# A change to a kernel

A Trainium2 kernel in raw Bass. Each change is traced through the code before it is run; then its result is given, and at the end why.

## The inputs

From the reference program:

~~~python
kernel_name = 'mk_macaron_d1_jaxref_r4_e87e2b'
~~~

The reference program's inputs, by name, type and shape:

~~~text
L0_attn_x: float32 [16, 512, 256]
L0_attn_Wq: float32 [256, 1024]
L0_attn_bq: float32 [1024]
L0_attn_Wkv: float32 [256, 2048]
L0_attn_bkv: float32 [2048]
L0_attn_Wo: float32 [1024, 256]
L0_attn_bo: float32 [256]
L0_ffn_slot_query: float32 [1, 16, 256]
L0_ffn_d_Wq: float32 [256, 256]
L0_ffn_d_Wk: float32 [256, 256]
L0_ffn_d_Wv: float32 [256, 256]
L0_ffn_d_Wo: float32 [256, 256]
L0_ffn_d_bq: float32 [256]
L0_ffn_d_bk: float32 [256]
L0_ffn_d_bv: float32 [256]
L0_ffn_d_bo: float32 [256]
L0_ffn_c_Wq: float32 [256, 256]
L0_ffn_c_Wk: float32 [256, 256]
L0_ffn_c_Wv: float32 [256, 256]
L0_ffn_c_Wo: float32 [256, 256]
L0_ffn_c_bq: float32 [256]
L0_ffn_c_bk: float32 [256]
L0_ffn_c_bv: float32 [256]
L0_ffn_c_bo: float32 [256]
L0_ffn_e_ln_g: float32 [16, 256]
L0_ffn_e_ln_b: float32 [16, 256]
L0_ffn_e_W1: float32 [16, 256, 1024]
L0_ffn_e_b1: float32 [16, 1024]
L0_ffn_e_Wg: float32 [16, 256, 1024]
L0_ffn_e_bg: float32 [16, 1024]
L0_ffn_e_W2: float32 [16, 1024, 256]
L0_ffn_e_b2: float32 [16, 256]
~~~

## The kernel

This version passes the check below. Parts that the changes do not touch are left out, as marked.

~~~python
from contextlib import ExitStack
import numpy as np
import concourse.bass as bass
from concourse import mybir
F32 = mybir.dt.float32
F32R = mybir.dt.float32r
BF16 = mybir.dt.bfloat16
ALU = mybir.AluOpType
ACT = mybir.ActivationFunctionType
AX = mybir.AxisListType
P = 128
B, S, D = 16, 512, 256
TT = S // P
DC = D // P
FH, FDH = 16, 16
NS = 16
HS = FH * NS
HPC = P // FDH
NE, F = 16, 1024
FK = F // P
AH, ADH = 16, 64
AW = AH * ADH
PAIRS = AH // 2
QUAD = 32
# ... lines 25 to 27 left out
    def __init__(self, sem, per, credit=0):
        self.sem, self.per, self.credit = sem, per, credit
    def at(self, j, n):
        assert n + self.credit >= 1 or not isinstance(j, int) or j * self.per + n + self.credit >= 1
        return j * self.per + (n + self.credit)
# ... lines 33 to 35 left out
def bcast(ap, axis, n):
    shape = list(ap.shape)
    return ap.unsqueeze(axis).broadcast_to(shape[:axis] + [n] + shape[axis:])
# ... lines 39 to 44 left out
        sb = lambda n, sh: s.enter_context(nc.sbuf_tensor(n, sh, F32))
        wq, wkT = sb("su_wq", [P, DC, D]), sb("su_wkT", [P, DC, D])
        sqT, bq, bk = sb("su_sqT", [P, DC, NS]), sb("su_bq", [P, DC]), sb("su_bk", [P, DC])
# ... lines 48 to 117 left out
    body(0, first=True)
# ... lines 119 to 123 left out
    for w, src, bias, bsrc, at in ((ring.w1, io["e_W1"], ring.b1, io["e_b1"], w_in[0]), (ring.wg, io["e_Wg"], ring.bg, io["e_bg"], w_in[1])):
# ... lines 125 to 128 left out
def dispatch_phase(nc, io, g, sem, f, x_dram, at_all, ring, w_in):
# ... lines 130 to 133 left out
    NB = 4
# ... lines 135 to 137 left out
    score_mm, max_s, bias_s, exp_s, recip_s, p_s = (
        c("score_mm", DC, DC), c("max", DC), c("bias", DC), c("exp", DC, DC), c("recip", 1), c("p", DC))
    pt_mm, pt_s, at_mm, at_s = c("pt_mm", 2, 4), c("pt", 2, 2), c("at_mm", 1, NB), c("at", 1, 2)
    with ExitStack() as s:
        sb = lambda nm, sh: s.enter_context(nc.sbuf_tensor(name(nm), sh, F32))
        pb = lambda nm, sh: s.enter_context(nc.psum_tensor(name(nm), sh, F32))
        xin, xn = sb("b_x", [P, 2, TT, D]), sb("b_xn", [P, NB, TT, D])
# ... lines 145 to 147 left out
        nmax, ebias, sums, rinv = (sb(x, [P, DC]) for x in ("b_nmax", "b_ebias", "b_sums", "b_rinv"))
        prob, probT = sb("b_prob", [P, 2, DC, S]), sb("b_probT", [P, TT, HS])
        ps_xt, ps_s = pb("ps_xt", [P, DC, S]), pb("ps_s", [P, DC, S])
        ps_pt, ps_at = pb("ps_pt", [P, TT, HS]), pb("ps_at", [P, 2, DC, HS])
# ... lines 152 to 227 left out
            def transpose_x(v):
                pe.wait_ge(xn_s.sem, xn_s.at(v.u, TT))
                pe.wait_ge(xt_s.sem, xt_s.at(v.u, 0))
                for c in range(DC):
                    for i in range(TT):
                        last = nc.tensor.transpose(ps_xt[:, c, i * P:(i + 1) * P],
                                                   xn[:, v.i, i, c * P:(c + 1) * P], g.ident[:])
                    last.then_inc(xt_mm.sem, 1)
            def scores(v):
                pe.wait_ge(xt_s.sem, xt_s.at(v.u, DC))
                pe.wait_ge(exp_s.sem, exp_s.at(v.u, 0))
                for m in range(DC):
                    for c in range(DC):
                        last = nc.tensor.matmul(ps_s[:, m, :], g.G[:, c, m * P:(m + 1) * P], xnT[:, c, :],
                                                start=(c == 0), stop=(c == DC - 1))
                    last.then_inc(score_mm.sem, 1)
# ... lines 244 to 283 left out
            def exps(v, m):
                act.wait_ge(pt_mm.sem, pt_mm.at(v.u, -2))
                act.wait_ge(bias_s.sem, bias_s.at(v.u, m + 1))
                nc.scalar.activation(prob[:, v.par, m, :], ps_s[:, m, :], ACT.Exp, bias=ebias[:, m:m + 1],
                                     accum_out=sums[:, m:m + 1]).then_inc(exp_s.sem, 1)
# ... lines 289 to 308 left out
    one = lambda x: sem(n(x))
    c = lambda x, per: Count(sem(n(x)), per)
    NP = NE // 2
    R = 2 * QUAD
    tab_in, padded, rows_s, v_mm, v_s, o_mm, o_s = (one(x) for x in ("tab", "pad", "rows", "v_mm", "v", "o_mm", "o"))
# ... lines 314 to 316 left out
    ugT_mm, ugT_s, y_mm, y_s, yT_mm, on_s = c("ugT_mm", 1), c("ugT", 1), c("y_mm", 1), c("y", 1), c("yT_mm", 1), c("on", 1)
    kv_mm, kv_s, bk_s = one("kv_mm"), one("kv"), one("bk")
    with ExitStack() as s:
        sb = lambda nm, sh: s.enter_context(nc.sbuf_tensor(name(nm), sh, F32))
        pb = lambda nm, sh: s.enter_context(nc.psum_tensor(name(nm), sh, F32))
        sq, bo = sb("t_sq", [P, 2, D]), sb("t_bo", [P, D])
        gT, bT, b2T = (sb(x, [P, DC, NE]) for x in ("t_gT", "t_bT", "t_b2T"))
        cwk, cwv = sb("t_cwk", [P, DC, D]), sb("t_cwv", [P, DC, D])
        bk, bv, bk4 = sb("t_bk", [P, DC]), sb("t_bv", [P, DC]), sb("t_bk4", [P, DC])
# ... lines 326 to 330 left out
        oT, onT = sb("t_oT", [P, DC, NE, B]), sb("t_onT", [P, DC, NE, B])
# ... lines 332 to 542 left out
def combine_phase(nc, io, g, sem, f, x_dram, out_dram, kT, vT):
# ... lines 544 to 546 left out
    W, NB = 2, 4
    NK = 2 * B // NB
    tab_in, half_s = sem(n("tab")), sem(n("half"))
# ... lines 550 to 553 left out
    xt_mm, xt_s, s_mm, s1_s, o_mm, pt_s = (c(x, 1, 1) for x in ("xt_mm", "xt", "s_mm", "s1", "o_mm", "pt"))
    nm_s, nmr_s = c("nm", 1), c("nmr", 1)
    max_s, sub_s, exp_s, sum_s, rec_s, p_s, xb_s = (c(x, 1) for x in ("max", "sub", "exp", "sum", "rec", "p", "xb"))
    pt_mm, o_s = c("pt_mm", 1, 2), c("o", 1, NB)
# ... lines 558 to 561 left out
    with ExitStack() as s:
        sb = lambda nm, sh: s.enter_context(nc.sbuf_tensor(name(nm), sh, F32))
        pb = lambda nm, sh: s.enter_context(nc.psum_tensor(name(nm), sh, F32))
        bq, bo, boh = sb("t_bq", [P, DC, P]), sb("t_bo", [P, W, D]), sb("t_boh", [P, W, D])
        xin, xb, xo = sb("b_x", [P, NB, W, D]), sb("b_xb", [P, NB, W, D]), sb("b_xo", [P, 2, W, D])
# ... lines 567 to 571 left out
        s1, prob = sb("b_s1", [P, W, HS]), sb("b_prob", [P, 2, W, HS])
# ... lines 573 to 575 left out
        ps_s, ps_pt, ps_o = pb("ps_s", [P, W, HS]), pb("ps_pt", [P, DC, W * P]), pb("ps_o", [P, 2, W, D])
# ... lines 577 to 579 left out
        def _(sp):
# ... lines 581 to 608 left out
        def _(dve):
# ... lines 610 to 633 left out
            def result(v):
                dve.wait_ge(o_mm.sem, o_mm.at(v.u, 1))
                dve.wait_ge(xb_s.sem, xb_s.at(v.u, 1))
                dve.wait_ge(out_s[v.p].sem, out_s[v.p].at(v.j, 0))
                nc.vector.scalar_tensor_tensor(xo[:, v.p], ps_o[:, v.p], 0.5, xb[:, v.i], ALU.mult, ALU.add)\
                    .then_inc(o_s.sem, 1)
# ... lines 640 to 655 left out
        def _(pool):
            pool.wait_ge(half_s, 1)
            def blocks(v):
# ... lines 659 to 681 left out
        def _(pe):
# ... lines 683 to 705 left out
            def transpose_x(v):
                pe.wait_ge(xn_s.sem, xn_s.at(v.u, W))
                pe.wait_ge(xt_s.sem, xt_s.at(v.u, 0))
                for ch in range(DC):
                    for i in range(W):
                        last = nc.tensor.transpose(ps_xt[:, ch, i * P:(i + 1) * P], xn[:, i, ch * P:(ch + 1) * P], g.ident[:])
                last.then_inc(xt_mm.sem, 1)
            def scores(v):
                pe.wait_ge(xt_s.sem, xt_s.at(v.u, 1))
                pe.wait_ge(g_s.sem, g_s.at(v.j, 1))
                pe.wait_ge(s1_s.sem, s1_s.at(v.u, 0))
                for i in range(W):
                    for ch in range(DC):
                        last = nc.tensor.matmul(ps_s[:, i, :], xnT[:, ch, i * P:(i + 1) * P], G[:, v.jp, ch, :],
                                                start=(ch == 0), stop=(ch == DC - 1))
                last.then_inc(s_mm.sem, 1)
# ... lines 722 to 762 left out
        def _(act):
# ... lines 764 to 774 left out
            def values(v):
                act.wait_ge(gu_mm.sem, gu_mm.at(v.j, 2))
                nc.scalar.copy(U[:, v.jp], ps_u[:]).then_inc(g_s.sem, 1)
# ... lines 778 to 784 left out
            def exps(v):
                act.wait_ge(sub_s.sem, sub_s.at(v.u, 1))
                act.wait_ge(pt_mm.sem, pt_mm.at(v.u, -1))
                nc.scalar.activation(prob[:, v.p], s1[:], ACT.Exp).then_inc(exp_s.sem, 1)
            def copy_p(v):
                act.wait_ge(pt_mm.sem, pt_mm.at(v.u, 1))
                act.wait_ge(o_mm.sem, o_mm.at(v.u, 0))
                nc.scalar.copy(pT[:], ps_pt[:]).then_inc(pt_s.sem, 1)
            def body(k, first=False, last=False):
                for i in range(NB):
# ... lines 795 to 803 left out
                    else:
# ... lines 805 to 809 left out
                        exps(unit(k, i))
# ... lines 811 to 818 left out
def attention_phase(nc, io, g, sem, x_dram, out_dram, ffn_sems):
    NP = PAIRS
    WIDTH = [S - kb * P for kb in range(TT)]
    OFF = {}
    TURNS = (None, ((0, 1), (0, 3)), ((0, 2), (1, 2)), ((1, 1), (1, 3)), ((0, 0),), ((1, 0),))
    at = 0
    for turn in TURNS[1:]:
        for hk in turn:
# ... lines 827 to 845 stand in the diff
    PLACE = [slice(o, o + (qt + 1) * P) for qt, o in enumerate((0, 128, 384, 768))]
    def need(eng, cnt, j, value):
        if isinstance(j, int) and j * cnt.per + value + cnt.credit <= 0:
            return
        eng.wait_ge(cnt.sem, cnt.at(j, value))
    def need_held(eng, cnt, j, value):
        if isinstance(j, int) and j * cnt.per + value + cnt.credit <= 0:
            return
        hold(g, eng, cnt.sem, cnt.at(j, value))
    class Slot:
        def __init__(self, j, p, first, last):
            self.j, self.p, self.first, self.last = j, p, first, last
# ... lines 858 to 865 stand in the diff
                slot(Slot(j, p, False, False))
            for p in range(LEAD):
                slot(Slot(j + 1, p, False, False))
        for p in range(LEAD, NP + LEAD):
            slot(Slot(B - 1, p, False, True))
    with ExitStack() as s:
        sb = lambda nm, sh, dt=F32: s.enter_context(nc.sbuf_tensor(n(nm), sh, dt))
        pb = lambda nm, sh: s.enter_context(nc.psum_tensor(n(nm), sh, F32))
        w_parts = {w: [sb(f"w{w}_{x}", [P, 2048], F32R) for x in ("hi", "lo")] for w in ("q", "k", "v", "o")}
# ... lines 875 to 897 stand in the diff
        block = s.enter_context(nc.Block())
        def products(ps, lhs, rhs):
            terms = [(a, b, ch) for a, b in ((0, 0), (0, 1), (1, 0)) for ch in range(len(lhs[0]))]
            for i, (a, b, ch) in enumerate(terms):
                last = nc.tensor.matmul(ps, lhs[a][ch], rhs[b][ch], start=(i == 0), stop=(i == len(terms) - 1))
            return last
        @block.sync
        def _(sp):
            tiles = lambda dram, j: dram[j].rearrange("(i p) d -> p i d", p=P)
            sp.dma_start(xin[:], tiles(x_dram, 0)).then_inc(x_in.sem, 16)
            def weights(i, w):
                sp.dma_start(w_stage[i].rearrange("p (c n) -> p c n", c=PAIRS if w == "o" else DC),
                             io["a_W" + w].rearrange("(c p) n -> p c n", p=P)).then_inc(w_in[i], 16)
# ... lines 911 to 941 stand in the diff
                if p == NP + OUT0 - 1:
                    need_held(sp, xo_s, j, NP)
                    sp.dma_start(tiles(out_dram, j), xout[:]).then_inc(out_s.sem, 16)
            program(sp, slot)
            sp.wait_ge(out_s.sem, out_s.at(B - 1, 16))
# ... lines 947 to 962 stand in the diff
                nc.gpsimd.tensor_tensor(xres[:, i, :], xres[:, i, :], bo[:], ALU.add).then_inc(xb_s.sem, 1)
# ... lines 964 to 978 stand in the diff
            dve.sem_inc(xo_s.sem, 1)
            def weight_low(i):
                dve.wait_ge(w_hi, i + 1)
                hi, lo = w_parts["qkvo"[i]]
                nc.vector.tensor_tensor(lo[:], w_stage[i], hi[:].bitcast(F32), ALU.subtract).then_inc(w_lo, 1)
            def moments(j):
                dve.wait_ge(x_in.sem, x_in.at(j, 16))
                layernorm_stats(nc, g, dve, xin, stats, mv, TT, stats_s, mom_s, j)
            def normalise(j):
                dve.wait_ge(rstd_s.sem, rstd_s.at(j, 1))
                for i in range(TT):
                    nc.vector.tensor_scalar(xin[:, i, :], xin[:, i, :], mv[:, i, 0:1], rstd[:, i:i + 1],
                                            ALU.subtract, ALU.mult).then_inc(xn_s.sem, 1)
# ... lines 992 to 1006 stand in the diff
                dve.wait_ge(wo_mm.sem, wo_mm.at(j, w + 1))
                if grp % 4 == 0:
                    dve.wait_ge(xb_s.sem, xb_s.at(j, TT * (w // NP + 1)))
# ... lines 1010 to 1044 stand in the diff
                nc.vector.tensor_tensor(oT[1][:, at[0], at[1], :], on[:], oT[0][:, at[0], at[1], :].bitcast(F32), ALU.subtract)\
# ... lines 1046 to 1083 stand in the diff
            normalise(0)
            dve.wait_ge(tab_in, 16 * 7)
            nc.vector.tensor_scalar(bqs[:], bq[:], ADH ** -0.5, None, ALU.mult).then_inc(bqs_s, 1)
# ... lines 1087 to 1092 stand in the diff
            act.sem_inc(out_s.sem, 16)
            def weight_high(i):
                act.wait_ge(w_in[i], 16)
                nc.scalar.copy(w_parts["qkvo"[i]][0][:], w_stage[i]).then_inc(w_hi, 1)
# ... lines 1097 to 1168 stand in the diff
            for i in range(2, 4):
                weight_high(i)
            act.wait_ge(bqs_s, 1)
            program(act, slot)
        @block.tensor
# ... lines 1174 to 1303 stand in the diff
    def __init__(self, sb):
        self.w1, self.wg = sb("w1", [P, 2, 2, DC, F]), sb("wg", [P, 2, 2, DC, F])
        self.w2 = sb("w2", [P, 2, 2, FK, D])
# ... lines 1307 to 1309 left out
def macaron_block(nc, io):
    sems = ExitStack()
    with sems, ExitStack() as s:
# ... lines 1313 to 1317 left out
        sb = lambda nm, sh: s.enter_context(nc.sbuf_tensor("sh_" + nm, sh, F32))
        g = Shared()
        g.ident, g.blkmask = sb("ident", [P, P]), sb("blkmask", [P, P])
        g.mhalf = sb("mhalf", [P, TT])
        g.G, g.cb = sb("G", [P, DC, HS]), sb("cb", [P, DC])
        g.wv_pad, g.bv_pad = sb("wv_pad", [P, DC, FH, QUAD]), sb("bv_pad", [P, 4])
        g.wo_pad = sb("wo_pad", [P, 4, D])
# ... lines 1325 to 1329 left out
        with nc.Block() as block:
            @block.gpsimd
            def _(pool):
# ... lines 1333 to 1335 left out
        def ffn(f, src, dst):
            with ExitStack() as t:
                kT = t.enter_context(nc.sbuf_tensor(f"ffn{f}_kT", [P, DC, NS, B], F32))
                vT = t.enter_context(nc.sbuf_tensor(f"ffn{f}_vT", [P, DC, NS, B], F32))
                with ExitStack() as u:
                    at_all = u.enter_context(nc.sbuf_tensor(f"ffn{f}_at", [P, DC, HS, B], F32))
                    ring = ExpertRing(lambda n, sh: u.enter_context(nc.sbuf_tensor(f"ffn{f}_{n}", sh, F32)))
                    w_in = [[sem(f"ex_{w}_in{i}") for i in range(2)] for w in ("w1", "wg", "w2")]
# ... lines 1344 to 1350 left out
def _rotary_order():
    half = ADH // 2
    return np.concatenate([np.arange(0, 16), half + np.arange(0, 16), np.arange(16, 32), half + np.arange(16, 32)])
def _rotary_tables():
    inv = (np.float32(1.0) / np.float32(10000.0) ** (np.arange(0, ADH, 2, dtype=np.float32) / np.float32(ADH))).astype(np.float32)
# ... lines 1356 to 1358 left out
    cos, sin = np.cos(ang)[:, freq].T, np.sin(ang)[:, freq].T * sign[:, None]
    return (np.ascontiguousarray(np.tile(t, (2, 1)).astype(np.float32)) for t in (cos, sin))
def kernel(**inputs):
# ... lines 1362 to 1365 left out
    cols = lambda v: np.ascontiguousarray(v.reshape(-1, P).T)
    rows = lambda v: np.ascontiguousarray(np.broadcast_to(v, (P,) + v.shape))
    byexp = lambda v: np.ascontiguousarray(v.reshape(NE, DC, P).transpose(2, 1, 0))
    pairs = lambda v: np.ascontiguousarray(np.broadcast_to(v[:, None, :], (NE, QUAD, F)).reshape(NE // 2, 2 * QUAD, F))
    order = _rotary_order()
    perm = lambda v: np.ascontiguousarray(v.reshape(-1, AH, ADH)[:, :, order].reshape(v.shape))
    cos, sin = _rotary_tables()
    bv_pad = np.zeros((4, 4, QUAD), np.float32)
    bv_pad[:, :, :FDH] = a["d_bv"].reshape(4, 4, FDH)
    wk, wv = a["a_Wkv"][:, :AW], a["a_Wkv"][:, AW:]
# ... lines 1376 to 1395 left out
    io = {k: nc.dram_tensor("in_" + k, v.shape, mybir.dt.from_np(v.dtype), kind="ExternalInput").ap() for k, v in arrays.items()}
# ... lines 1397 to 1400 left out
~~~

## The check

Each version is built for the chip and then run in the instruction-level simulator with its race detector on. The run must end, and the outputs must be finite and agree with the reference within bounds. A version can fail by a data race, a semaphore race, a deadlock, NaN or inf, wrong values, a read of memory that it has not written, or a refusal by the build. The simulator fills memory that was never written with NaN and refuses most reads of bytes that still belong to an earlier tile.

## Change 1, to the kernel above

~~~diff
--- before.py
+++ after.py
@@ -827,19 +827,20 @@
             OFF[hk] = at
             at += WIDTH[hk[1]]
     FULL = sum(WIDTH)
-    X_LOAD, X_STATS, X_TURN, XRES, OUT0, LEAD = 4, 5, 6, 1, 4, 4
+    X_LOAD, X_TURN, XRES, OUT0, LEAD = 4, 5, 1, 4, 4
+    UNITS = (((3, 0),), ((2, 0),), ((1, 0), (0, 2 * P)))
     n = lambda x: f"att_{x}"
     c = lambda x, per, credit=0: Count(sem(n(x)), per, credit)
     one = lambda x: sem(n(x))
-    tab_in, w_hi, w_lo, bqs_s = (one(x) for x in ("tab", "w_hi", "w_lo", "bqs"))
+    tab_in, w_hi, w_lo, bqs_s, bo_mm, bo_s = (one(x) for x in ("tab", "w_hi", "w_lo", "bqs", "bo_mm", "bo"))
     w_in = [one(f"w{w}_in") for w in "qkvo"]
     x_in, xres_in, out_s = c("x_in", 16), c("xres_in", 16), c("out", 16, 16)
     stats_s, mom_s, veps_s, rstd_s, xn_s = c("stats", TT), c("moments", TT), c("veps", 1), c("rstd", 1), c("xn", TT)
     xt_mm, xhi_s, xlo_s = c("xt_mm", DC), c("xhi", DC), c("xlo", DC)
-    z_mm, z_s, swap_s, sin_s, sum_s, hi_s, lo_s = (
-        [c(f"{x}_{w}", per * NP) for w in "qk"]
-        for x, per in (("z_mm", 1), ("z", 1), ("swap", 128), ("sin", 1), ("sum", 1), ("hi", 1), ("lo", 1)))
-    s_mm, mask_s, max_s, exp_s, rec_s = c("s_mm", 4 * NP), c("mask", 4 * NP), c("max", 4 * NP), c("exp", 8 * NP), c("rec", NP)
+    z_mm, z_s, sin_s, sum_s, hi_s, lo_s = ([c(f"{x}_{w}", NP) for w in "qk"] for x in ("z_mm", "z", "sin", "sum", "hi", "lo"))
+    swap_s = c("swap", 128 * NP)
+    s_mm, mask_s, max_s, exp_s = c("s_mm", 3 * NP), c("mask", 3 * NP), c("max", 4 * NP), c("exp", 8 * NP)
+    inv_s, rec_s = c("inv", NP), c("rec", NP)
     pt_mm, pta_s, ptv_s, pv_mm = c("pt_mm", 6 * NP), c("pta", 4 * NP), c("ptv", 2 * NP), c("pv_mm", NP)
     on_s, ohi_s, olo_s = c("on", NP), c("ohi", NP), c("olo", NP)
     v_mm, v_s, wo_mm, xb_s, xo_s = c("v_mm", NP), c("v", NP), c("wo_mm", NP, 1), c("xb", TT), c("xo", NP, 1)
@@ -858,8 +859,16 @@
             self.at = p % NP
         def has(self, q):
             return (q >= 0 or not self.first) and (q < NP or not self.last)
+        def values(self):
+            if self.at == X_TURN:
+                return [u for u in (self.p + 1, self.p + 2) if self.has(u)]
+            if self.at == X_TURN + 1:
+                return []
+            return [self.p + 1] if self.has(self.p + 1) else []
+        def output(self):
+            return self.p >= OUT0 or not self.first
     def program(eng, slot):
-        for p in range(-1, LEAD):
+        for p in range(-2, LEAD):
             slot(Slot(0, p, True, False))
         with eng.Fori(0, B - 1) as j:
             for p in range(LEAD, NP):
@@ -875,23 +884,28 @@
         split = lambda w: [t[:].rearrange("p (c n) -> p c n", c=(PAIRS if w == "o" else DC)) for t in w_parts[w]]
         wq, wk, wv, wo = (split(w) for w in ("q", "k", "v", "o"))
         cos, sin = sb("cos", [P, S]), sb("sin", [P, S])
-        bq, bqs, bk = sb("bq", [P, PAIRS]), sb("bqs", [P, PAIRS]), sb("bk", [P, PAIRS])
-        bv, bo = sb("bv", [P, AW]), sb("bo", [P, D])
+        bq, bqs, bk, bvc = (sb(x, [P, PAIRS]) for x in ("bq", "bqs", "bk", "bvc"))
+        bo = sb("bo", [P, D])
         masked = sb("masked", [P, P], BF16)
         xin, xres, acc, xout = (sb(x, [P, TT, D]) for x in ("x", "xres", "acc", "xout"))
         stats, mv, veps, rstd = sb("st", [P, TT, 6]), sb("mv", [P, TT, 2]), sb("ve", [P, TT]), sb("rs", [P, TT])
         xT = [sb(f"xT_{x}", [P, DC, S], F32R) for x in ("hi", "lo")]
         v = sb("v_sb", [P, 2, TT, 2 * P])
-        z, zs = sb("z_sb", [P, 2, S]), sb("zs", [P, 2, S])
+        z, zs = sb("z_sb", [P, 2, 2, S]), sb("zs", [P, 2, 2, S])
         qk = [[sb(f"{w}T_{x}", [P, 2, S], F32R) for x in ("hi", "lo")] for w in "qk"]
         prob = sb("prob", [P, 2, 2, FULL])
-        nmax, sums, rinv = sb("nmax", [P, 2, TT, 2]), sb("sums", [P, 2, TT, 2]), sb("rinv", [P, TT, 2, ADH])
+        nmax, sums = sb("nmax", [P, 2, TT, 2]), sb("sums", [P, 2, TT, 2])
+        rsum, rinv = sb("rsum", [P, TT, 2]), sb("rinv", [P, TT, 2, ADH])
         probT = sb("probT", [P, 2 * FULL])
         R, on = sb("R", [P, 2, S]), sb("on", [P, S])
         oT = [sb(f"oT_{x}", [P, 2, 2, S], F32R) for x in ("hi", "lo")]
         ps_s = [pb(f"ps_s{i}", [P, 2, S]) for i in range(2)]
         ps_z = [pb(f"ps_z{i}", [P, S]) for i in range(2)]
-        ps_pt, ps_pv = pb("ps_pt", [P, S]), pb("ps_pv", [P, S])
+        ps_p = [pb(f"ps_p{i}", [P, S]) for i in range(2)]
+        turn_bank = lambda p, k: ps_p[(p + k) % 2]
+        mix_bank = lambda p: ps_p[p % 2]
+        v_bank = lambda u: ps_z[1 if u % NP == X_TURN + 2 else 0]
+        out_bank = lambda w: ps_z[0 if (w + OUT0) % NP == X_TURN else 1]
         flat = prob[:].rearrange("p a h n -> p (a h n)")
         w_stage = [flat[:, 0:2048], flat[:, 2048:4096], v[:].rearrange("p a t n -> p (a t n)"), probT[:, 0:2048]]
         of_head = lambda hh: slice(hh * ADH, (hh + 1) * ADH)
@@ -911,31 +925,29 @@
             for i, w in enumerate("qk"):
                 weights(i, w)
             for dst, src in ((bq[:], io["a_bq"]), (bk[:], io["a_bk"]), (cos[:], io["cos"]), (sin[:], io["sin"]),
-                             (masked[:], io["masked"]), (bv[:], io["a_bv"]), (bo[:], io["a_bo"])):
+                             (masked[:], io["masked"]), (bo[:], io["a_bo"])):
                 sp.dma_start(dst, src).then_inc(tab_in, 16)
+            sp.dma_start(bvc[:], io["a_bv"][0].rearrange("(q p) -> p q", p=P), allow_slow_non_contiguous=True).then_inc(tab_in, 16)
             for i, w in enumerate("vo"):
                 weights(2 + i, w)
             for h in ffn_sems:
                 sp.sem_clear(h)
-            def swap(j, p, i):
-                need_held(sp, z_s[i], j, p + 1)
+            def swap(j, u):
+                for part in z_s:
+                    need_held(sp, part, j, u + 1)
                 for at in range(0, P, 32):
                     for a, b in ((at, at + 16), (at + 16, at)):
-                        sp.dma_start(zs[a:a + 16, i, :], z[b:b + 16, i, :]).then_inc(swap_s[i].sem, 16)
+                        sp.dma_start(zs[a:a + 16, u % 2], z[b:b + 16, u % 2]).then_inc(swap_s.sem, 16)
             def slot(t):
                 j, p = t.j, t.p
-                if t.at == NP - 1 and t.has(p + 1):
-                    swap(j, p + 1, 0)
-                if t.has(p + 1):
-                    swap(j, p + 1, 1)
-                if t.at != X_TURN and t.has(p + 2):
-                    swap(j, p + 2, 0)
                 if p == XRES:
                     need_held(sp, xo_s, j, 2 - NP)
                     sp.dma_start(xres[:], tiles(x_dram, j)).then_inc(xres_in.sem, 16)
                 if p == X_LOAD and not t.last:
                     need_held(sp, xt_mm, j, DC)
                     sp.dma_start(xin[:], tiles(x_dram, j + 1)).then_inc(x_in.sem, 16)
+                if t.has(p + 2):
+                    swap(j, p + 2)
                 if p == OUT0 - 1 and not t.first:
                     need_held(sp, xo_s, j, 0)
                     sp.dma_start(tiles(out_dram, j - 1), xout[:]).then_inc(out_s.sem, 16)
@@ -947,16 +959,18 @@
         @block.gpsimd
         def _(pool):
             pool.wait_ge(tab_in, 16 * 7)
-            def rotate(j, p, i):
-                pool.wait_ge(swap_s[i].sem, swap_s[i].at(j, 128 * (p + 1)))
-                nc.gpsimd.tensor_tensor(z[:, i, :], z[:, i, :], cos[:], ALU.mult)
-                nc.gpsimd.tensor_tensor(zs[:, i, :], zs[:, i, :], sin[:], ALU.mult).then_inc(sin_s[i].sem, 1)
-                pool.wait_ge(sin_s[i].sem, sin_s[i].at(j, p + 1))
-                nc.gpsimd.tensor_tensor(z[:, i, :], z[:, i, :], zs[:, i, :], ALU.add).then_inc(sum_s[i].sem, 1)
-            def key_low(j, p):
-                pool.wait_ge(hi_s[1].sem, hi_s[1].at(j, p + 1))
+            def rotate(j, u, i):
+                m = u % 2
+                if i == 1:
+                    pool.wait_ge(swap_s.sem, swap_s.at(j, 128 * (u + 1)))
+                nc.gpsimd.tensor_tensor(z[:, m, i, :], z[:, m, i, :], cos[:], ALU.mult)
+                nc.gpsimd.tensor_tensor(zs[:, m, i, :], zs[:, m, i, :], sin[:], ALU.mult).then_inc(sin_s[i].sem, 1)
+                pool.wait_ge(sin_s[i].sem, sin_s[i].at(j, u + 1))
+                nc.gpsimd.tensor_tensor(z[:, m, i, :], z[:, m, i, :], zs[:, m, i, :], ALU.add).then_inc(sum_s[i].sem, 1)
+            def key_low(j, u):
+                pool.wait_ge(hi_s[1].sem, hi_s[1].at(j, u + 1))
                 hi, lo = qk[1]
-                nc.gpsimd.tensor_tensor(lo[:, p % 2, :], z[:, 1, :], hi[:, p % 2, :].bitcast(F32), ALU.subtract)\
+                nc.gpsimd.tensor_tensor(lo[:, u % 2, :], z[:, u % 2, 1, :], hi[:, u % 2, :].bitcast(F32), ALU.subtract)\
                     .then_inc(lo_s[1].sem, 1)
             def residual(j, i):
                 pool.wait_ge(xres_in.sem, xres_in.at(j, 16))
@@ -964,15 +978,16 @@
             def slot(t):
                 j, p = t.j, t.p
                 if t.has(p + 1):
+                    rotate(j, p + 1, 1)
                     rotate(j, p + 1, 0)
-                    rotate(j, p + 1, 1)
                     key_low(j, p + 1)
                 if p in (XRES + 1, XRES + 2):
                     for i in range(2):
                         residual(j, 2 * (p - XRES - 1) + i)
-                if p == X_STATS and not t.last:
+                if p == X_LOAD and not t.last:
                     layernorm_rstd(nc, g, pool, mv, veps, rstd, TT, mom_s, veps_s, rstd_s, j + 1)
             layernorm_rstd(nc, g, pool, mv, veps, rstd, TT, mom_s, veps_s, rstd_s, 0)
+            pool.wait_ge(bo_s, 1)
             program(pool, slot)
         @block.vector
         def _(dve):
@@ -992,15 +1007,8 @@
             def x_low(j):
                 for ch in range(DC):
                     dve.wait_ge(xhi_s.sem, xhi_s.at(j, ch + 1))
-                    nc.vector.tensor_tensor(xT[1][:, ch, :], ps_z[ch][:], xT[0][:, ch, :].bitcast(F32), ALU.subtract)\
+                    nc.vector.tensor_tensor(xT[1][:, ch, :], ps_z[1 - ch][:], xT[0][:, ch, :].bitcast(F32), ALU.subtract)\
                         .then_inc(xlo_s.sem, 1)
-            def values(j, u):
-                ch, half = u // 2, u % 2
-                need(dve, pv_mm, j, 2 * (ch - 2) + 2)
-                dve.wait_ge(v_mm.sem, v_mm.at(j, u + 1))
-                cols = slice((ch % 4) * 2 * P, (ch % 4 + 1) * 2 * P)
-                nc.vector.tensor_tensor(v[:, ch % 2, 2 * half:2 * half + 2, :], ps_z[1][:].rearrange("p (t n) -> p t n", t=2),
-                                        bcast(bv[:, cols], 1, 2), ALU.add).then_inc(v_s.sem, 1)
             def result(j, w):
                 grp, half = w // 2, w % 2
                 t = slice(2 * half, 2 * half + 2)
@@ -1010,35 +1018,37 @@
                 if grp % 4 == 3:
                     dve.wait_ge(out_s.sem, out_s.at(j, 16 * (w // NP)))
                 dst, src = (xout if grp % 4 == 3 else acc), (xres if grp % 4 == 0 else acc)
-                nc.vector.tensor_tensor(dst[:, t, :], ps_z[1][:].rearrange("p (t d) -> p t d", t=2), src[:, t, :], ALU.add)\
+                nc.vector.tensor_tensor(dst[:, t, :], out_bank(w)[:].rearrange("p (t d) -> p t d", t=2), src[:, t, :], ALU.add)\
                     .then_inc(xo_s.sem, 1)
-            def query_low(j, p):
-                dve.wait_ge(hi_s[0].sem, hi_s[0].at(j, p + 1))
+            def query_low(j, u):
+                dve.wait_ge(hi_s[0].sem, hi_s[0].at(j, u + 1))
                 hi, lo = qk[0]
-                nc.vector.tensor_tensor(lo[:, p % 2, :], z[:, 0, :], hi[:, p % 2, :].bitcast(F32), ALU.subtract)\
+                nc.vector.tensor_tensor(lo[:, u % 2, :], z[:, u % 2, 0, :], hi[:, u % 2, :].bitcast(F32), ALU.subtract)\
                     .then_inc(lo_s[0].sem, 1)
             def largest(j, p, i):
-                qt, ps = TT - 1 - i, ps_s[i % 2]
-                diagonal = ps[:, :, qt * P:(qt + 1) * P]
-                dve.wait_ge(s_mm.sem, s_mm.at(j, 4 * p + i + 1))
-                nc.vector.tensor_tensor(diagonal, diagonal, bcast(masked[:], 1, 2), ALU.add).then_inc(mask_s.sem, 1)
-                dve.wait_ge(mask_s.sem, mask_s.at(j, 4 * p + i + 1))
-                nc.vector.tensor_reduce(nmax[:, p % 2, qt, :], ps[:, :, 0:(qt + 1) * P], AX.X, ALU.max, negate=True)\
-                    .then_inc(max_s.sem, 1)
+                ps, tiles = ps_s[(3 * p + i) % 2], UNITS[i]
+                (qt, at), blocks = tiles[0], len(tiles)
+                diagonal = ps[:, :, at + qt * P:at + (qt + blocks) * P].rearrange("p h (b k) -> p h b k", k=P)
+                dve.wait_ge(s_mm.sem, s_mm.at(j, 3 * p + i + 1))
+                nc.vector.tensor_tensor(diagonal, diagonal, bcast(bcast(masked[:], 1, blocks), 1, 2), ALU.add).then_inc(mask_s.sem, 1)
+                dve.wait_ge(mask_s.sem, mask_s.at(j, 3 * p + i + 1))
+                for qt, at in tiles:
+                    nc.vector.tensor_reduce(nmax[:, p % 2, qt, :], ps[:, :, at:at + (qt + 1) * P], AX.X, ALU.max, negate=True)\
+                        .then_inc(max_s.sem, 1)
             def reciprocals(j, p):
                 dve.wait_ge(exp_s.sem, exp_s.at(j, 8 * p + 8))
-                need(dve, pt_mm, j, 6 * (p - 1) + 1)
-                nc.vector.reciprocal(rinv[:], bcast(sums[:, p % 2], 3, ADH)).then_inc(rec_s.sem, 1)
+                need(dve, rec_s, j, p)
+                nc.vector.reciprocal(rsum[:], sums[:, p % 2]).then_inc(inv_s.sem, 1)
             def copy_pt(j, p, k):
                 need(dve, pv_mm, j, p)
                 dve.wait_ge(pt_mm.sem, pt_mm.at(j, 6 * p + k + 1))
                 a = OFF[TURNS[k][0]]
-                nc.vector.tensor_copy(probT[:, a:a + S], ps_pt[:]).then_inc(ptv_s.sem, 1)
+                nc.vector.tensor_copy(probT[:, a:a + S], turn_bank(p, k)[:]).then_inc(ptv_s.sem, 1)
             def divide(j, p):
                 dve.wait_ge(pv_mm.sem, pv_mm.at(j, p + 1))
                 dve.wait_ge(pta_s.sem, pta_s.at(j, 4 * p + 1))
                 need(dve, ohi_s, j, p)
-                nc.vector.tensor_tensor(on[:], ps_pv[:], R[:, p % 2, :], ALU.mult).then_inc(on_s.sem, 1)
+                nc.vector.tensor_tensor(on[:], mix_bank(p)[:], R[:, p % 2, :], ALU.mult).then_inc(on_s.sem, 1)
             def low_part(j, p):
                 dve.wait_ge(ohi_s.sem, ohi_s.at(j, p + 1))
                 at = (p // 2) % 2, p % 2
@@ -1046,38 +1056,31 @@
                     .then_inc(olo_s.sem, 1)
             def slot(t):
                 j, p = t.j, t.p
+                if t.has(p):
+                    largest(j, p, 0)
                 if t.has(p - 1):
                     reciprocals(j, p - 1)
                 if t.has(p):
-                    largest(j, p, 0)
+                    largest(j, p, 1)
+                if t.has(p - 2):
+                    divide(j, p - 2)
+                if p == X_TURN + 1 and not t.last:
+                    x_low(j + 1)
                 if p == X_TURN and not t.last:
                     normalise(j + 1)
-                if t.has(p - 2):
-                    divide(j, p - 2)
-                if t.has(p):
-                    largest(j, p, 1)
-                if t.at != NP - 1 and t.has(p + 1):
-                    query_low(j, p + 1)
                 if t.has(p - 2):
                     low_part(j, p - 2)
                 if t.has(p - 1):
                     copy_pt(j, p - 1, 1)
+                    copy_pt(j, p - 1, 3)
                 if t.has(p):
                     largest(j, p, 2)
-                if t.at == NP - 1 and t.has(p + 1):
+                if t.has(p + 1):
                     query_low(j, p + 1)
-                if t.has(p + 1):
-                    values(j, p + 1)
-                if p == X_STATS and not t.last:
+                if t.output():
+                    result(j, p - OUT0)
+                if p == X_LOAD and not t.last:
                     moments(j + 1)
-                if t.has(p - 1):
-                    copy_pt(j, p - 1, 3)
-                if p >= OUT0 or not t.first:
-                    result(j, p - OUT0)
-                if t.has(p):
-                    largest(j, p, 3)
-                if p == X_TURN and not t.last:
-                    x_low(j + 1)
             moments(0)
             for i in range(2):
                 weight_low(i)
@@ -1087,6 +1090,8 @@
             x_low(0)
             for i in range(2, 4):
                 weight_low(i)
+            dve.wait_ge(bo_mm, 1)
+            nc.vector.tensor_tensor(bo[:], ps_p[0][:, 0:D], bo[:], ALU.add).then_inc(bo_s, 1)
             program(dve, slot)
         @block.scalar
         def _(act):
@@ -1097,72 +1102,83 @@
             def x_high(j):
                 for ch in range(DC):
                     act.wait_ge(xt_mm.sem, xt_mm.at(j, ch + 1))
-                    nc.scalar.copy(xT[0][:, ch, :], ps_z[ch][:]).then_inc(xhi_s.sem, 1)
-            def evacuate(j, p, i):
-                act.wait_ge(z_mm[i].sem, z_mm[i].at(j, p + 1))
-                need(act, lo_s[i], j, p)
-                at = p % NP
-                nc.scalar.activation(z[:, i, :], ps_z[0][:], ACT.Identity, bias=(bqs, bk)[i][:, at:at + 1],
+                    nc.scalar.copy(xT[0][:, ch, :], ps_z[1 - ch][:]).then_inc(xhi_s.sem, 1)
+            def evacuate(j, u, i):
+                act.wait_ge(z_mm[i].sem, z_mm[i].at(j, u + 1))
+                need(act, lo_s[i], j, u - 1)
+                at = u % NP
+                nc.scalar.activation(z[:, u % 2, i, :], ps_z[i][:], ACT.Identity, bias=(bqs, bk)[i][:, at:at + 1],
                                      scale=(ADH ** -0.5, 1.0)[i]).then_inc(z_s[i].sem, 1)
-            def high(j, p, i):
-                act.wait_ge(sum_s[i].sem, sum_s[i].at(j, p + 1))
-                need(act, s_mm, j, 4 * (p - 1))
-                nc.scalar.copy(qk[i][0][:, p % 2, :], z[:, i, :]).then_inc(hi_s[i].sem, 1)
-            def exps(j, p, i):
-                qt = TT - 1 - i
+            def high(j, u, i):
+                act.wait_ge(sum_s[i].sem, sum_s[i].at(j, u + 1))
+                need(act, s_mm, j, 3 * (u - 1))
+                nc.scalar.copy(qk[i][0][:, u % 2, :], z[:, u % 2, i, :]).then_inc(hi_s[i].sem, 1)
+            def exps(j, p, qt):
+                i = min(TT - 1 - qt, 2)
+                ps, at = ps_s[(3 * p + i) % 2], dict(UNITS[i])[qt]
                 need(act, pt_mm, j, 6 * (p - 1))
-                act.wait_ge(max_s.sem, max_s.at(j, 4 * p + i + 1))
+                act.wait_ge(max_s.sem, max_s.at(j, 4 * p + TT - qt))
                 for hh in range(2):
-                    nc.scalar.activation(prob[:, p % 2, hh, PLACE[qt]], ps_s[i % 2][:, hh, 0:(qt + 1) * P], ACT.Exp,
+                    nc.scalar.activation(prob[:, p % 2, hh, PLACE[qt]], ps[:, hh, at:at + (qt + 1) * P], ACT.Exp,
                                          bias=nmax[:, p % 2, qt, hh:hh + 1],
                                          accum_out=sums[:, p % 2, qt, hh:hh + 1]).then_inc(exp_s.sem, 1)
+            def spread(j, p):
+                act.wait_ge(inv_s.sem, inv_s.at(j, p + 1))
+                need(act, pt_mm, j, 6 * (p - 1) + 1)
+                nc.scalar.copy(rinv[:], bcast(rsum[:], 3, ADH)).then_inc(rec_s.sem, 1)
+            def values(j, u):
+                ck, half = u // 2, u % 2
+                act.wait_ge(v_mm.sem, v_mm.at(j, u + 1))
+                need(act, pv_mm, j, 2 * (ck - 2) + 2)
+                nc.scalar.copy(v[:, ck % 2, 2 * half:2 * half + 2, :], v_bank(u)[:].rearrange("p (t n) -> p t n", t=2))\
+                    .then_inc(v_s.sem, 1)
             def copy_r(j, p):
                 need(act, on_s, j, p - 1)
                 act.wait_ge(pt_mm.sem, pt_mm.at(j, 6 * p + 1))
-                nc.scalar.copy(R[:, p % 2, :], ps_pt[:]).then_inc(pta_s.sem, 1)
+                nc.scalar.copy(R[:, p % 2, :], turn_bank(p, 0)[:]).then_inc(pta_s.sem, 1)
             def copy_pt(j, p, k):
                 need(act, pv_mm, j, p)
                 act.wait_ge(pt_mm.sem, pt_mm.at(j, 6 * p + k + 1))
                 a = OFF[TURNS[k][0]]
-                nc.scalar.copy(probT[:, a:a + S], ps_pt[:]).then_inc(pta_s.sem, 1)
+                nc.scalar.copy(probT[:, a:a + S], turn_bank(p, k)[:]).then_inc(pta_s.sem, 1)
             def high_part(j, p):
                 act.wait_ge(on_s.sem, on_s.at(j, p + 1))
                 need(act, wo_mm, j, 2 * (p // 2) - 2)
                 nc.scalar.copy(oT[0][:, (p // 2) % 2, p % 2, :], on[:]).then_inc(ohi_s.sem, 1)
             def slot(t):
                 j, p = t.j, t.p
-                if t.at == NP - 1 and t.has(p + 1):
-                    evacuate(j, p + 1, 0)
-                if t.has(p + 1):
-                    evacuate(j, p + 1, 1)
+                if p == X_TURN + 1 and not t.last:
+                    x_high(j + 1)
                 if t.has(p):
-                    exps(j, p, 0)
-                if t.at != NP - 1 and t.has(p + 1):
-                    high(j, p + 1, 0)
+                    exps(j, p, 3)
+                if t.has(p - 1):
+                    spread(j, p - 1)
+                if t.has(p):
+                    exps(j, p, 2)
                 if t.has(p - 2):
                     high_part(j, p - 2)
+                if t.has(p + 2):
+                    evacuate(j, p + 2, 0)
                 if t.has(p - 1):
                     copy_r(j, p - 1)
-                if t.has(p):
-                    exps(j, p, 1)
-                if t.at == NP - 1 and t.has(p + 1):
-                    high(j, p + 1, 0)
-                if t.at != X_TURN and t.has(p + 2):
-                    evacuate(j, p + 2, 0)
-                if t.has(p):
-                    exps(j, p, 2)
-                if t.has(p - 1):
-                    copy_pt(j, p - 1, 2)
+                if t.has(p + 2):
+                    evacuate(j, p + 2, 1)
                 if t.has(p + 1):
                     high(j, p + 1, 1)
                 if t.has(p - 1):
+                    copy_pt(j, p - 1, 2)
+                for u in t.values():
+                    values(j, u)
+                if t.has(p + 1):
+                    high(j, p + 1, 0)
+                if t.has(p):
+                    exps(j, p, 1)
+                if t.has(p - 1):
                     copy_pt(j, p - 1, 4)
                 if t.has(p):
-                    exps(j, p, 3)
+                    exps(j, p, 0)
                 if t.has(p - 1):
                     copy_pt(j, p - 1, 5)
-                if p == X_TURN and not t.last:
-                    x_high(j + 1)
             for i in range(2):
                 weight_high(i)
             x_high(0)
@@ -1174,130 +1190,148 @@
         def _(pe):
             pe.sem_inc(wo_mm.sem, 1)
             pe.wait_ge(tab_in, 16 * 7)
-            def transpose_x(j):
+            def transpose_x(j, first=False):
                 pe.wait_ge(xn_s.sem, xn_s.at(j, TT))
-                need(pe, z_s[1], j, 0)
-                need(pe, xo_s, j, X_TURN - OUT0 + 1 - NP)
                 for ch in range(DC):
+                    if not first:
+                        cnt, value = ((v_s, 0), (xo_s, X_TURN - OUT0 + 1 - NP))[ch]
+                        pe.wait_ge(cnt.sem, cnt.at(j, value))
                     for i in range(TT):
-                        last = nc.tensor.transpose(ps_z[ch][:, i * P:(i + 1) * P], xin[:, i, ch * P:(ch + 1) * P], g.ident[:])
+                        last = nc.tensor.transpose(ps_z[1 - ch][:, i * P:(i + 1) * P], xin[:, i, ch * P:(ch + 1) * P], g.ident[:])
                     last.then_inc(xt_mm.sem, 1)
-            def project(j, p, i):
-                at = p % NP
-                if i == 1:
-                    need(pe, z_s[0], j, p + 1)
-                elif at == 0:
-                    pe.wait_ge(xlo_s.sem, xlo_s.at(j, DC * (p // NP + 1)))
+            def output_bias():
+                pe.wait_ge(w_in[3], 16)
+                raw = w_stage[3].rearrange("p (c n) -> p c n", c=PAIRS)
+                for q in range(PAIRS):
+                    last = nc.tensor.matmul(ps_p[0][:, 0:D], bvc[:, q:q + 1].broadcast_to([P, P]), raw[:, q, :],
+                                            start=(q == 0), stop=(q == PAIRS - 1))
+                last.then_inc(bo_mm, 1)
+            def project(t, u, i):
+                j, at = t.j, u % NP
+                if at == 0:
+                    pe.wait_ge(xlo_s.sem, xlo_s.at(j, DC * (u // NP + 1)))
+                elif i == 0:
+                    if at == 1:
+                        need(pe, z_s[0], j, u)
+                    else:
+                        need(pe, v_s, j, u - 1)
                 else:
-                    need(pe, z_s[1], j, p)
+                    need(pe, xo_s, j, u - 2 - OUT0)
+                    if t.first:
+                        need(pe, z_s[1], j, u)
                 w = (wq, wk)[i]
-                products(ps_z[0][:], [[part[:, ch, at * P:(at + 1) * P] for ch in range(DC)] for part in w],
+                products(ps_z[i][:], [[part[:, ch, at * P:(at + 1) * P] for ch in range(DC)] for part in w],
                          [[part[:, ch, :] for ch in range(DC)] for part in xT]).then_inc(z_mm[i].sem, 1)
-            def values(j, u):
-                ck, half = u // 2, u % 2
-                if u % NP == 0:
-                    pe.wait_ge(xlo_s.sem, xlo_s.at(j, DC * (u // NP + 1)))
-                else:
-                    need(pe, xo_s, j, u - 1 - OUT0)
+            def values(t, u, half):
+                ck, side, second = u // 2, u % 2, v_bank(u) is ps_z[1]
+                if half == 0:
+                    part = z_s[1 if second else 0]
+                    pe.wait_ge(part.sem, part.at(t.j, u + (1 if second else 2) if t.has(u + 1) else u + 1))
                 cols = slice((ck % 4) * 2 * P, (ck % 4 + 1) * 2 * P)
-                for k in range(2):
-                    at = slice((2 * half + k) * P, (2 * half + k + 1) * P)
-                    out = products(ps_z[1][:, k * 2 * P:(k + 1) * 2 * P], [[part[:, ch, at] for ch in range(DC)] for part in xT],
-                                   [[part[:, ch, cols] for ch in range(DC)] for part in wv])
-                out.then_inc(v_mm.sem, 1)
+                at = slice((2 * side + half) * P, (2 * side + half + 1) * P)
+                out = products(v_bank(u)[:, half * 2 * P:(half + 1) * 2 * P], [[part[:, ch, at] for ch in range(DC)] for part in xT],
+                               [[part[:, ch, cols] for ch in range(DC)] for part in wv])
+                if half == 1:
+                    out.then_inc(v_mm.sem, 1)
             def scores(j, p, i):
-                qt, ps = TT - 1 - i, ps_s[i % 2]
+                ps = ps_s[(3 * p + i) % 2]
                 if i == 0:
                     for part in lo_s:
                         pe.wait_ge(part.sem, part.at(j, p + 1))
-                need(pe, exp_s, j, 8 * p + 2 * i - 2)
-                wide = max((qt + 1) * P, 2 * P)
+                need(pe, exp_s, j, 8 * p + (-4, 0, 2)[i])
                 q, k = qk
-                for m, (a, b) in enumerate(((0, 0), (0, 1), (1, 0))):
-                    for hh in range(2):
-                        last = nc.tensor.matmul(ps[:, hh, 0:wide], q[a][of_head(hh), p % 2, qt * P:(qt + 1) * P],
-                                                k[b][of_head(hh), p % 2, 0:wide], start=(m == 0), stop=(m == 2))
+                for qt, at in UNITS[i]:
+                    wide = max((qt + 1) * P, 2 * P)
+                    for m, (a, b) in enumerate(((0, 0), (0, 1), (1, 0))):
+                        for hh in range(2):
+                            last = nc.tensor.matmul(ps[:, hh, at:at + wide], q[a][of_head(hh), p % 2, qt * P:(qt + 1) * P],
+                                                    k[b][of_head(hh), p % 2, 0:wide], start=(m == 0), stop=(m == 2))
                 last.then_inc(s_mm.sem, 1)
             def spread_sums(j, p):
                 pe.wait_ge(rec_s.sem, rec_s.at(j, p + 1))
-                need(pe, pta_s, j, 4 * p)
                 for qt in range(TT):
-                    last = nc.tensor.transpose(ps_pt[:, qt * P:(qt + 1) * P], rinv[:, qt].rearrange("p h e -> p (h e)"), g.ident[:])
+                    last = nc.tensor.transpose(turn_bank(p, 0)[:, qt * P:(qt + 1) * P], rinv[:, qt].rearrange("p h e -> p (h e)"), g.ident[:])
                 last.then_inc(pt_mm.sem, 1)
             def transposes(j, p, k):
                 if k == 1:
-                    pe.wait_ge(exp_s.sem, exp_s.at(j, 8 * p + 8))
-                if k in (2, 4):
-                    pe.wait_ge(ptv_s.sem, ptv_s.at(j, 2 * p + k // 2))
+                    need(pe, on_s, j, p)
+                elif k in (2, 4):
+                    pe.wait_ge(pta_s.sem, pta_s.at(j, 4 * p + k // 2))
                 else:
-                    pe.wait_ge(pta_s.sem, pta_s.at(j, 4 * p + (k + 1) // 2))
+                    pe.wait_ge(ptv_s.sem, ptv_s.at(j, 2 * p + (k - 1) // 2))
                 at = 0
                 for hh, kb in TURNS[k]:
                     for qt in range(kb, TT):
-                        last = nc.tensor.transpose(ps_pt[:, at:at + P], prob[:, p % 2, hh, PLACE[qt]][:, kb * P:(kb + 1) * P], g.ident[:])
+                        last = nc.tensor.transpose(turn_bank(p, k)[:, at:at + P], prob[:, p % 2, hh, PLACE[qt]][:, kb * P:(kb + 1) * P], g.ident[:])
                         at += P
                 last.then_inc(pt_mm.sem, 1)
             def mix(j, p):
                 pe.wait_ge(pta_s.sem, pta_s.at(j, 4 * p + 4))
                 pe.wait_ge(ptv_s.sem, ptv_s.at(j, 2 * p + 2))
                 pe.wait_ge(v_s.sem, v_s.at(j, 2 * (p // 2) + 2))
-                need(pe, on_s, j, p)
                 for kb in range(TT):
                     for hh in range(2):
                         col = (p % 2) * P + hh * ADH
-                        last = nc.tensor.matmul(ps_pv[of_head(hh), kb * P:S], v[:, (p // 2) % 2, kb, col:col + ADH],
+                        last = nc.tensor.matmul(mix_bank(p)[of_head(hh), kb * P:S], v[:, (p // 2) % 2, kb, col:col + ADH],
                                                 probT[:, OFF[hh, kb]:OFF[hh, kb] + WIDTH[kb]], start=(kb == 0), stop=(kb == TT - 1))
                 last.then_inc(pv_mm.sem, 1)
-            def output(j, w, values_before):
+            def output(t, w, k):
                 grp, half = w // 2, w % 2
-                pe.wait_ge(olo_s.sem, olo_s.at(j, 2 * grp + 2))
-                if values_before:
-                    pe.wait_ge(v_s.sem, v_s.at(j, w + OUT0 + 2))
-                else:
-                    pe.wait_ge(xo_s.sem, xo_s.at(j, w))
-                for k in range(2):
-                    at = slice((2 * half + k) * P, (2 * half + k + 1) * P)
-                    pairs = [(2 * grp + m) % NP for m in range(2)]
-                    out = products(ps_z[1][:, k * D:(k + 1) * D], [[part[:, grp % 2, m, at] for m in range(2)] for part in oT],
-                                   [[part[:, q, :] for q in pairs] for part in wo])
-                out.then_inc(wo_mm.sem, 1)
+                if k == 0:
+                    pe.wait_ge(olo_s.sem, olo_s.at(t.j, 2 * grp + 2))
+                    if t.at == X_TURN or t.last and t.p == X_TURN + 1:
+                        pe.wait_ge(v_s.sem, v_s.at(t.j, t.p + 2))
+                    elif t.last and t.p > X_TURN + 1:
+                        pe.wait_ge(xo_s.sem, xo_s.at(t.j, w))
+                    else:
+                        pe.wait_ge(z_s[1].sem, z_s[1].at(t.j, t.p + 3))
+                at = slice((2 * half + k) * P, (2 * half + k + 1) * P)
+                pairs = [(2 * grp + m) % NP for m in range(2)]
+                out = products(out_bank(w)[:, k * D:(k + 1) * D], [[part[:, grp % 2, m, at] for m in range(2)] for part in oT],
+                               [[part[:, q, :] for q in pairs] for part in wo])
+                if k == 1:
+                    out.then_inc(wo_mm.sem, 1)
             def slot(t):
                 j, p = t.j, t.p
+                first_value, turned, out = t.values()[0:1], t.has(p - 1), t.output()
                 if t.has(p):
                     scores(j, p, 0)
-                if t.at == NP - 1 and t.has(p + 1):
-                    project(j, p + 1, 0)
-                if t.has(p + 1):
-                    project(j, p + 1, 1)
+                    scores(j, p, 1)
                 if t.has(p - 2):
                     mix(j, p - 2)
-                if t.has(p):
-                    scores(j, p, 1)
-                if t.has(p - 1):
+                if t.has(p + 2):
+                    project(t, p + 2, 0)
+                if turned:
                     spread_sums(j, p - 1)
-                if t.at != X_TURN and t.has(p + 2):
-                    project(j, p + 2, 0)
-                if t.has(p - 1):
+                if t.has(p + 2):
+                    project(t, p + 2, 1)
+                if turned:
                     transposes(j, p - 1, 1)
+                for u in first_value:
+                    values(t, u, 0)
+                if turned:
+                    transposes(j, p - 1, 2)
+                for u in first_value:
+                    values(t, u, 1)
+                if turned:
+                    transposes(j, p - 1, 3)
+                for u in t.values()[1:]:
+                    for half in range(2):
+                        values(t, u, half)
                 if t.has(p):
                     scores(j, p, 2)
-                if t.has(p + 1):
-                    values(j, p + 1)
-                if t.has(p - 1):
-                    transposes(j, p - 1, 2)
-                if p >= OUT0 or not t.first:
-                    output(j, p - OUT0, t.has(p + 1))
-                if t.has(p - 1):
-                    transposes(j, p - 1, 3)
-                if t.has(p):
-                    scores(j, p, 3)
-                if t.has(p - 1):
+                if out:
+                    output(t, p - OUT0, 0)
+                if turned:
                     transposes(j, p - 1, 4)
+                if out:
+                    output(t, p - OUT0, 1)
+                if turned:
+                    transposes(j, p - 1, 5)
                 if p == X_TURN and not t.last:
                     transpose_x(j + 1)
-                if t.has(p - 1):
-                    transposes(j, p - 1, 5)
-            transpose_x(0)
+            transpose_x(0, first=True)
+            output_bias()
             pe.wait_ge(w_lo, 4)
             program(pe, slot)
 class ExpertRing:
~~~

### Trace

1. Hunks in order.
- Constants: X_TURN 6→5, X_STATS gone, UNITS added; `bo_mm`, `bo_s`, `inv_s` new, `swap_s` single, score counts 4→3 per unit.
- `Slot.values`, `Slot.output`; the prologue starts at -2.
- Buffers: `z`, `zs` doubled, `bvc` for `bv`, `rsum` new; `ps_pt`/`ps_pv` become `ps_p[0..1]`, with bank lambdas.
- SP: bvc load, joint swap. Pool: rotate 1 before 0. DVE: packed `largest`, `rsum`, `bo` sum. ACT: `spread`, `values`. PE: two projection banks, `output_bias`, split values/output.

2. Space. PSUM: ps_s 4 banks, ps_z 2, ps_p 2, total 8. SBUF attention bytes: weights 65536; cos/sin 4096; small tables 128+1024+256; four x tiles 16384; statistics 160; xT 8192; v 8192; z/zs 16384; qk 16384; prob 20480; nmax/sums/rsum/rinv 2208; probT 10240; R/on 6144; oT 16384. The sum is 192192. Printed shared tensors add 11304, giving 203496 against about 212992. It fits, apart from tensors in omitted lines.

3. Setup. `tab_in` gets six loads plus bvc, which matches `16 * 7`. `output_bias` waits `w_in[3]`; `raw` is [P, 8, 256], and bvc column q holds bv[128q+p], matching row (c p) of Wo. Each output row is bv·Wo. Normalised probabilities sum to one, so moving the V bias here is algebraically right. DVE waits `bo_mm`, Pool waits `bo_s` before residuals. Is raw overwritten early? probT is written only after `pt_mm`, later on PE; v only after `v_mm`, behind `w_lo` 4.

4. z ring. `evacuate(u)` needs `lo_s[i]` at u-1, so unit u-2 is consumed. The swap waits both `z_s` at u+1, so both `lo_s` of u-2 are complete, hence zs is free. Eight DMAs of 16 make 128; the wait is 128(u+1), a full count. Rotation 1 takes that wait and rotation 0 follows it on Pool. Trips: swap(0) at p=-2, swap(1) at -1, rotate(0) at -1.

5. Projection banks, i=0 on ps_z[0]. Slot p projects u=p+2; the last value there is values(p), and `need(pe, v_s, j, u - 1)` is exactly p+1. Slot 6 has u=8 and waits xlo 4. Slot 7 has u=9, at=1, with no value in slot 6, so z_s[0] 9 is right. Values u=p+1 wait z_s[0] u+2; in slot 5, unit 6 waits 8 and unit 7, on ps_z[1], waits z_s[1] 8. In the last batch unit 7 waits 8 by the else arm.

6. i=1 on ps_z[1]. Slot p waits xo value p-4, result p-5. Question: at j=0, p=4, u=6, `t.first` is False and xo_s is met by its credit alone; is unit 5 evacuated? `project(6,0)` just before waits v_s 5, and ACT runs `values(4)` in slot 3 after `evacuate(5,1)`; ACT's queue is strict FIFO. It closes through that wait.

7. Output banks: w=1 uses ps_z[0] in slot 5 and waits v_s 7, which is value 6. Slots 4, 6 and 7 wait z_s[1] at p+3. Last batch: p=6 waits v_s 8 (value 7 in ps_z[1]); p=7..11 wait xo w.

8. The x turn. ch 0 goes to ps_z[1] after v_s 8(j+1), ch 1 to ps_z[0] after raw count 8j+3, that is results 0 and 1 plus the credit. No earlier projection is pending, since values 6 and 7 waited on both. x_high is at slot 6, after PE's last xT reads. `project(8,·)` waits both xlo increments. xin loads at slot 4, moments at slot 4, normalise at slot 5.

9. ps_p rotation: in slot p, mix(p-2) takes bank p%2, then k0..k5 of p-1 alternate from the other bank. mix waits pta +4 and ptv +2, covering k4 and k5 before it; k0 follows k5's copy. k1 waits on_s p-1 (mix bank read); k2 waits pta +1 (R); k3 ptv +1; k4 pta +2; k5 ptv +2. ACT order R,2,4,5 and DVE order 1,3 match. prob readiness comes by exp→inv→rec→k0. First user after the bias: k0 of unit 0 in ps_p[0], behind DVE's bo sum through inv/rec.

10. `rsum` is rewritten only at rec_s p; `rinv` waits the previous k0. `sums` reuse is behind pt_mm 6(p-1). v reuse: values 6,7 wait pv_mm 4, and mix(3) is earlier in slot 5.

11. Scores. Buffer sequence 3p+i: the waits 8p-4, 8p, 8p+2 name the exps of the unit two back. Unit 2 writes qt=1 at 0..255 and qt=0 at 256..511, one bank per head. The second group's start clears bits, not data, after the first group ended. The diagonal is columns 128..383: two mask blocks, right for both tiles. Operands [P,2,blocks,128] match, with one PSUM tensor input plus an SBUF mask. Max counts 1,2,3,4 match `TT - qt`.

12. Question in unit 2: DVE's reduce of qt=1 raises max_s to 4p+3, and `exps(j, p, 1)` may read columns 0..255 while DVE's next reduce reads 256..383 of the same banks. Nothing printed orders these two reads. The Trainium skill's PSUM page says that two engines reading one bank × quadrant at once collide. Bytes are disjoint and both are reads, so no value hazard exists in the ordinary sense; whether the check counts read-read bank overlap is not settled by the code. This stays open.

13. Deadlock walk, slot p: PE scores 0,1 use exps of slot p-1. ACT exps 3 and DVE largest 0 allow reciprocals, then spread, then k0. divide needs mix(p-2), already issued. evacuate 0, copy_r, evacuate 1 follow PE's project 0, k0, project 1. DVE copies 1 and 3 come before largest 2, while PE issues k1..k3 before scores 2. PE's output wait on its bank needs only evacuate 1, except in slot 5 and the last batch. ACT's high 0 needs Pool's rotate, whose swap was issued a slot earlier. ACT exps 1 and 0 follow, then k5's copy. Slot 5's transpose_x needs result(1), whose output precedes it. Slot 6's x_high starts after PE slot 5. No cycle appears.

14. Weighing: the counts, banks and lifetimes all close, and the bias algebra holds. The riskiest new access that could change values is ps_z sharing, closed by `need(pe, v_s, j, u - 1)`. The one residue is the read-read bank overlap of step 12, possible on some schedules and a conflict only if the checker polices reads. The forecast is a pass, with B as the alternative.

Verdict before the run: it passes the check (chance of passing: 66 in 100).

### Result

The version failed with a semaphore race.

~~~text
SemaphoreRace: Pool (I-4194) waits for semaphore $233 att_swap >= 128, which can be met by SP (I-3937) (incremented it to 16), SP (I-3938) (incremented it to 32), SP (I-3939) (incremented it to 48), SP (I-3940) (incremented it to 64), SP (I-3941) (incremented it to 80), SP (I-3942) (incremented it to 96), SP (I-3943) (incremented it to 112), SP (I-3944) (incremented it to 128) and also by SP (I-3941) (incremented it to 80), SP (I-3942) (incremented it to 96), SP (I-3943) (incremented it to 112), SP (I-3944) (incremented it to 128), SP (I-3949) (incremented it to 144), SP (I-3950) (incremented it to 160), SP (I-3951) (incremented it to 176), SP (I-3952) (incremented it to 192): on hardware the wait may pass after either.
~~~

## Trying a fix

Pool's wait for `att_swap` >= 128 is `rotate(0, 0, 1)`, which should count the eight DMAs of unit 0, SP I-3937 to I-3944. The message also fills it with four of those and four of unit 1, I-3949 to I-3952. The new `z` and `zs` rings let `evacuate(1, i)` pass before any `lo_s`, so SP issues `swap(0, 1)` without Pool having passed the wait or unit 0's DMAs having landed. The single `swap_s = c("swap", 128 * NP)` set this off; step 4 called its count full. Here the swap's increments get one semaphore per ring place. Then unit u+2 is safe: its swap waits `z_s`, `evacuate` waits `lo_s` of unit u, and that follows Pool's wait for u. Delaying the next swap instead would undo the ring. No other printed DMA semaphore that change 1 touches shows this slip.

~~~diff
--- before.py
+++ after.py
@@ -839,5 +839,5 @@
     xt_mm, xhi_s, xlo_s = c("xt_mm", DC), c("xhi", DC), c("xlo", DC)
     z_mm, z_s, sin_s, sum_s, hi_s, lo_s = ([c(f"{x}_{w}", NP) for w in "qk"] for x in ("z_mm", "z", "sin", "sum", "hi", "lo"))
-    swap_s = c("swap", 128 * NP)
+    swap_s = [c(f"swap{m}", 64 * NP) for m in range(2)]
     s_mm, mask_s, max_s, exp_s = c("s_mm", 3 * NP), c("mask", 3 * NP), c("max", 4 * NP), c("exp", 8 * NP)
     inv_s, rec_s = c("inv", NP), c("rec", NP)
@@ -938,5 +938,5 @@
                 for at in range(0, P, 32):
                     for a, b in ((at, at + 16), (at + 16, at)):
-                        sp.dma_start(zs[a:a + 16, u % 2], z[b:b + 16, u % 2]).then_inc(swap_s.sem, 16)
+                        sp.dma_start(zs[a:a + 16, u % 2], z[b:b + 16, u % 2]).then_inc(swap_s[u % 2].sem, 16)
             def slot(t):
                 j, p = t.j, t.p
@@ -963,5 +963,5 @@
                 m = u % 2
                 if i == 1:
-                    pool.wait_ge(swap_s.sem, swap_s.at(j, 128 * (u + 1)))
+                    pool.wait_ge(swap_s[m].sem, swap_s[m].at(j, 128 * (u // 2 + 1)))
                 nc.gpsimd.tensor_tensor(z[:, m, i, :], z[:, m, i, :], cos[:], ALU.mult)
                 nc.gpsimd.tensor_tensor(zs[:, m, i, :], zs[:, m, i, :], sin[:], ALU.mult).then_inc(sin_s[i].sem, 1)
~~~

Each semaphore now gets four swaps of 128 a batch, 512 or `64 * NP`; unit 8 waits for 640 past the batch base, as unit 0 of the next batch would. The following swap on it is ordered after Pool's wait. One semaphore more is allocated, and the reported index 233 leaves some doubt about room. The larger risk is a fault hidden so far, such as the PSUM bank overlap of step 12. A pass remains likelier. Chance of passing: 76 in 100.

The patched version failed with a data race.

~~~text
PsumBankConflict: PSUM bank conflict (core 0): Activation READ(att_ps_s0) and the earlier DVE READ(att_ps_s0) both use PSUM bank 0, partitions 0-31, and nothing orders them: the earlier instruction is DVE instruction #766 and engine Activation is only synchronized with DVE instructions through #765. Two engines may not access one 2048-byte PSUM bank within the same 32-partition quadrant at the same time, reads included and whether or not their bytes overlap (here partitions 0-127 on DVE and 0-127 on Activation): the bank is one single-ported RAM per partition and the hardware does not arbitrate. On trn2 the NEFF runs to completion and NRT reports TRAINIUM_NC_ERROR_TYPE_PSUM_COLLISION (NRT_EXEC_COMPLETED_WITH_ERR, code 1004), a colliding read can return corrupted data and a colliding Activation or DVE write is mostly dropped; measured for every pairing of a PE write, an Activation read or write and a DVE read or write in one block, clean across quadrants and across banks. Order the two with a semaphore wait, or put them on different banks. (neuron-cc's scheduler fences such pairs, in 
~~~

### A second try, on top of the first

The semaphore race is gone; a second fault that it hid now shows, the overlap that step 12 left open. The message, cut at its end, says that an Activation read of `att_ps_s0` is ordered only behind DVE instructions through #765, while DVE #766 reads the same bank 0. Score unit 2 packs qt=1 and qt=0 into one bank per head. After the first of its two reduces `max_s` is 4p+3, which `exps(j, p, 1)` accepts, while the second reduce still has to read that bank. The packing in `UNITS` set this off: waiting per tile was enough when each tile had its own unit. The activations for qt=1 and qt=0 must both wait for 4p+4, with qt=3 and qt=2 keeping 4p+1 and 4p+2. Separate banks would undo the packing.

~~~diff
--- before.py
+++ after.py
@@ -1118,5 +1118,5 @@
                 ps, at = ps_s[(3 * p + i) % 2], dict(UNITS[i])[qt]
                 need(act, pt_mm, j, 6 * (p - 1))
-                act.wait_ge(max_s.sem, max_s.at(j, 4 * p + TT - qt))
+                act.wait_ge(max_s.sem, max_s.at(j, 4 * p + (4, 4, 2, 1)[qt]))
                 for hh in range(2):
                     nc.scalar.activation(prob[:, p % 2, hh, PLACE[qt]], ps[:, hh, at:at + (qt + 1) * P], ACT.Exp,
~~~

DVE issues its second reduce right behind the first, with no wait between, so the stricter count adds no cycle. Scores reuse a bank only after its exps, which now follow every reduce of it. Recounting the banks of `ps_z` and `ps_p` by engine finds each handover behind a wait. No space or counter changes. What remains is a later fault, in values or in left-out lines; a pass is expected. Chance of passing: 84 in 100.

The patched version passed the check.

The pass confirms both patches together, in the simulator; the patched version was not run on a chip. They cure both faults. One more semaphore is spent, and the first exp of score unit 2 no longer overlaps DVE's second reduce, an overlap that the shared bank forbids. "Delaying the next swap instead would undo the ring" is too strong: `evacuate` could still run ahead, and only the overlap of two swaps would go.

## Why change 1 failed

A wait for a count of DMA increments still in flight is safe from a DMA increment that it does not count only when that increment is ordered after the wait, or after the increments that it does count. `swap(j, 1)` had neither: `evacuate` holds it with `need(act, lo_s[i], j, u - 1)`, which returns at once for u=1 in the first batch and later asks only for the low part of unit u-2, so a swap is never ordered after Pool's wait for unit u-1. Before the change one z buffer served all units, and `evacuate` needed `lo_s` at p, so Pool had already waited for the previous swap of that part.

A chip could be harmed too (not run): the Trainium skill's DMA page says that two in-flight DMAs sharing a semaphore can pass the wait early, leaving stale partitions.

The second rule is the one that step 12 quotes: two engines need an order on one bank and quadrant, reads included. Before, each query tile had its own score unit and one reduce, so the max count that released its exps also ended DVE's reads of that bank.

The trace in hindsight. Step 4 went wrong. It wrote "Eight DMAs of 16 make 128; the wait is 128(u+1), a full count" and checked only when the z and zs bytes become free. It took the first counts to belong to unit 0, though its own trips, "swap(0) at p=-2, swap(1) at -1, rotate(0) at -1", show the overlap. Comparing the new `need(act, lo_s[i], j, u - 1)` with the removed `need(act, lo_s[i], j, p)` would have shown the lost ordering. Step 14's "the counts, banks and lifetimes all close" falls with it.

Step 12 found the second fault and left it open as "not settled by the code". The check does police reads against reads, as the second run shows; the first run stopped at the swap race and so hid it. Having found no order between the two reads and a rule against them, the trace should have forecast a failure. Step 14's "a conflict only if the checker polices reads" is false too: by the page that step 12 names, the two reads collide on a chip whatever a checker does.

To carry over. When a change double-buffers data filled by DMA and removes a wait on the previous unit, check whether the next unit's DMAs can be in flight on the same semaphore; if so, a full-looking count does not identify which DMAs landed. When a change packs two tiles into one PSUM bank, order the accesses of different engines by bank and quadrant, not by tile.
